# A change to a kernel

A Trainium2 kernel in Tile. Each change is traced through the code before it is run; then its result is given, and at the end why.

## The inputs

From the reference program:

~~~python
kernel_name = 'mk_decoder_preln_d1_seqx_r2_3ebc81'
~~~

The reference program's inputs, by name, type and shape:

~~~text
x: float32 [4, 2048, 512]
ctx_1024: float32 [4, 77, 512]
L0_attn_log_dt: float32 [64]
L0_attn_log_Lambda_real: float32 [64]
L0_attn_Lambda_imag: float32 [64]
L0_attn_V: complex64 [64, 64]
L0_attn_Vinv: complex64 [64, 64]
L0_xattn_Wq: float32 [512, 512]
L0_xattn_Wk: float32 [512, 512]
L0_xattn_Wv: float32 [512, 512]
L0_xattn_Wo: float32 [512, 512]
L0_ffn_W_exp: float32 [512, 2048]
L0_ffn_b_exp: float32 [2048]
L0_ffn_up_weights: float32 [11, 1024, 2, 2]
L0_ffn_up_bias: float32 [2048]
L0_ffn_down_weights: float32 [11, 1024, 2, 2]
L0_ffn_W_con: float32 [2048, 512]
L0_ffn_b_con: float32 [512]
L0_ffn_down_bias: float32 [512]
~~~

## The kernel

This version passes the check below.

~~~python
import math
from contextlib import ExitStack
import numpy as np
import concourse.bass as bass
import concourse.tile as tile
from concourse import mybir
from concourse.masks import make_identity
from concourse._compat import with_exitstack
F32 = mybir.dt.float32
I32 = mybir.dt.int32
AF = mybir.ActivationFunctionType
ALU = mybir.AluOpType
AX = mybir.AxisListType
P = 128
T, B, D = 4, 2048, 512
NS = 64
NK, NH, DH = 77, 16, 32
HID = 2048
NC = D // P
NB = HID // P
NU = B // P
HC = D + 1
LOW = 7
HIGH = 4
LN_EPS = 1e-5
MAGIC = 12582912.0
def _f32(v):
    return float(np.float32(v))
def _split(v, bits, n):
    out = []
    for _ in range(n - 1):
        m, e = math.frexp(v)
        s = math.ldexp(math.trunc(m * 2.0 ** bits), e - bits)
        out.append(s)
        v -= s
    return out + [_f32(v)]
def _exp(nc, pool, out, x, n):
    k = pool.tile([NS, n], F32, tag=f"exp_k{n}", name="exp_k")
    r = pool.tile([NS, n], F32, tag=f"exp_r{n}", name="exp_r")
    p = pool.tile([NS, n], F32, tag=f"exp_p{n}", name="exp_p")
    ki = pool.tile([NS, n], I32, tag=f"exp_i{n}", name="exp_i")
    nc.vector.tensor_scalar(k, x, 1.0 / math.log(2.0), MAGIC, ALU.mult, ALU.add)
    nc.vector.tensor_scalar(k, k, -MAGIC, None, ALU.add)
    nc.vector.tensor_scalar(k, k, -126.0, 127.0, ALU.max, ALU.min)
    hi, lo = _split(math.log(2.0), 12, 2)
    nc.vector.scalar_tensor_tensor(r, k, -hi, x, ALU.mult, ALU.add)
    nc.vector.scalar_tensor_tensor(r, k, -lo, r, ALU.mult, ALU.add)
    nc.vector.tensor_scalar(p, r, 1.0 / math.factorial(8), None, ALU.mult)
    for i in range(7, 0, -1):
        nc.vector.scalar_tensor_tensor(p, p, 1.0 / math.factorial(i), r, ALU.add, ALU.mult)
    nc.vector.tensor_scalar(k, k, 127.0, 8388608.0, ALU.add, ALU.mult)
    nc.vector.tensor_copy(ki, k)
    nc.vector.scalar_tensor_tensor(out, p, 1.0, ki.bitcast(F32), ALU.add, ALU.mult)
def _recurrence_taps(nc, pool, psum, ssm_vec, ssm_vt, ssm_vinv, gt):
    vec = pool.tile([NS, 3], F32, name="vec")
    vt = pool.tile([NS, 3, NS], F32, name="vt")
    pz = pool.tile([NS, 2, 2 * NS], F32, tag="pz", bufs=2, name="pz")
    nc.sync.dma_start(out=vec, in_=ssm_vec)
    nc.sync.dma_start(out=vt[:, 0:2, :], in_=ssm_vt)
    nc.sync.dma_start(out=pz, in_=ssm_vinv)
    e = pool.tile([NS, 2], F32, name="e")
    _exp(nc, pool, e, vec[:, 0:2], 2)
    dt = e[:, 0:1]
    th = pool.tile([NS, 2], F32, name="th")
    nc.vector.tensor_tensor(th[:, 0:1], e[:, 1:2], dt, ALU.mult)
    nc.vector.tensor_scalar(th[:, 0:1], th[:, 0:1], -1.0, None, ALU.mult)
    nc.vector.tensor_tensor(th[:, 1:2], vec[:, 2:3], dt, ALU.mult)
    mag = pool.tile([NS, 1], F32, name="mag")
    _exp(nc, pool, mag, th[:, 0:1], 1)
    k = pool.tile([NS, 1], F32, name="k")
    r = pool.tile([NS, 2], F32, name="r")
    nc.vector.tensor_scalar(k, th[:, 1:2], 0.5 / math.pi, MAGIC, ALU.mult, ALU.add)
    nc.vector.tensor_scalar(k, k, -MAGIC, None, ALU.add)
    prev = th[:, 1:2]
    for c in _split(2.0 * math.pi, 8, 5):
        nc.vector.scalar_tensor_tensor(r[:, 0:1], k, -c, prev, ALU.mult, ALU.add)
        prev = r[:, 0:1]
    nc.vector.tensor_scalar(r[:, 0:1], r[:, 0:1], -3.1415925, 3.1415925, ALU.max, ALU.min)
    nc.vector.tensor_scalar(r[:, 1:2], r[:, 0:1], 0.5, None, ALU.mult)
    sn = pool.tile([NS, 2], F32, name="sn")
    nc.scalar.activation(sn, r, AF.Sin)
    az = pool.tile([NS, 2], F32, name="az")
    nc.vector.tensor_tensor(az[:, 0:1], sn[:, 1:2], sn[:, 1:2], ALU.mult)
    nc.vector.tensor_scalar(az[:, 0:1], az[:, 0:1], -2.0, 1.0, ALU.mult, ALU.add)
    nc.vector.tensor_tensor(az[:, 0:1], az[:, 0:1], mag, ALU.mult)
    nc.vector.tensor_tensor(az[:, 1:2], sn[:, 0:1], mag, ALU.mult)
    nc.vector.tensor_scalar(vt[:, 2, :], vt[:, 1, :], -1.0, None, ALU.mult)
    nc.vector.tensor_scalar(pz, pz, dt, None, ALU.mult)
    nc.gpsimd.memset(gt, 0.0)
    for j in range(T):
        ps = psum.tile([P, 512], F32, tag="f", name="ps_g")
        nc.tensor.matmul(ps[:, 0:NS], lhsT=pz[:, 0, :], rhs=vt[:, 0, :], start=True, stop=False)
        nc.tensor.matmul(ps[:, 0:NS], lhsT=pz[:, 1, :], rhs=vt[:, 2, :], start=False, stop=True)
        for h in range(2):
            q = slice(h * NS, (h + 1) * NS)
            nc.vector.tensor_scalar(gt[q, j, q], ps[q, 0:NS], 2.0, None, ALU.mult)
        if j == T - 1:
            break
        rr = psum.tile([P, 512], F32, tag="f", name="ps_rr")[0:NS, 0 : 2 * NS]
        ri = psum.tile([P, 512], F32, tag="f", name="ps_ri")[0:NS, 0 : 2 * NS]
        nc.tensor.matmul(rr, lhsT=vt[:, 0, :], rhs=pz[:, 0, :], start=True, stop=False)
        nc.tensor.matmul(rr, lhsT=vt[:, 2, :], rhs=pz[:, 1, :], start=False, stop=True)
        nc.tensor.matmul(ri, lhsT=vt[:, 0, :], rhs=pz[:, 1, :], start=True, stop=False)
        nc.tensor.matmul(ri, lhsT=vt[:, 1, :], rhs=pz[:, 0, :], start=False, stop=True)
        nxt = pool.tile([NS, 2, 2 * NS], F32, tag="pz", bufs=2, name="pz_next")
        ti = pool.tile([NS, 2, 2 * NS], F32, tag="ti", name="ti")
        nc.vector.tensor_scalar(ti[:, 0, :], ri, az[:, 1:2], None, ALU.mult)
        nc.vector.scalar_tensor_tensor(nxt[:, 0, :], rr, az[:, 0:1], ti[:, 0, :], ALU.mult, ALU.subtract)
        nc.vector.tensor_scalar(ti[:, 1, :], rr, az[:, 1:2], None, ALU.mult)
        nc.vector.scalar_tensor_tensor(nxt[:, 1, :], ri, az[:, 0:1], ti[:, 1, :], ALU.mult, ALU.add)
        pz = nxt
def _keys_values(nc, psum, ctx_t, wk_t, wv_t, kbd, vsb, room):
    wk = room[:, 0, :].rearrange("p (c e) -> p c e", c=NC)
    wv = room[:, 1, :].rearrange("p (c e) -> p c e", c=NC)
    ct = room[:, 2, 0 : NC * T * NK].rearrange("p (c k) -> p c k", c=NC)
    nc.sync.dma_start(out=ct, in_=ctx_t.rearrange("(c p) k -> p c k", p=P))
    nc.sync.dma_start(out=wk, in_=wk_t.rearrange("(c p) e -> p c e", p=P))
    nc.sync.dma_start(out=wv, in_=wv_t.rearrange("(c p) e -> p c e", p=P))
    nc.gpsimd.memset(kbd, 0.0)
    for g in range(NC):
        ps = psum.tile([P, 512], F32, tag="h", name="ps_k")
        for c in range(NC):
            nc.tensor.matmul(ps[:, 0 : T * NK], lhsT=wk[:, c, g * P : (g + 1) * P], rhs=ct[:, c, :],
                             start=c == 0, stop=c == NC - 1)
        for j in range(4):
            q = slice(j * DH, (j + 1) * DH)
            nc.vector.tensor_copy(kbd[q, :, g, j * NK : (j + 1) * NK],
                                  ps[q, 0 : T * NK].rearrange("p (b k) -> p b k", b=T))
    for b in range(T):
        ps = psum.tile([P, 512], F32, tag="h", name="ps_v")
        for c in range(NC):
            nc.tensor.matmul(ps[0:NK, :], lhsT=ct[:, c, b * NK : (b + 1) * NK], rhs=wv[:, c, :],
                             start=c == 0, stop=c == NC - 1)
        nc.scalar.copy(vsb[:, b, :], ps[0:NK, :])
def _low_products(nc, low, transposed):
    e, off = low[:, 0 : 2 * NB], 2 * NB
    for s in range(1, LOW):
        n = 2 ** s
        w = low[:, off : off + NB * 2 * n]
        off += NB * 2 * n
        if transposed:
            v, old = w.rearrange("p (x c) -> p x c", c=2), e.unsqueeze(2).to_broadcast([P, NB * n, 2])
        else:
            v = w.rearrange("p (b r x) -> p b r x", b=NB, r=2)
            old = e.rearrange("p (b x) -> p b x", b=NB).unsqueeze(2).to_broadcast([P, NB, 2, n])
        nc.gpsimd.tensor_tensor(v, v, old, ALU.mult)
        e = w
    return e.rearrange("p (b x) -> p b x", b=NB)
def _high_products(nc, pool, high, by_end):
    e = None
    for q in range(HIGH):
        n = 2 ** q
        h = NB // (2 * n)
        new = pool.tile([P, NB, 2 * n], F32, tag=f"hp{q}", name=f"hp{q}")
        if by_end and q == HIGH - 1:
            v = new.rearrange("p (t l) (h f g) -> p h f g t l", h=h, f=2, t=2)
        else:
            v = new.rearrange("p (h f g) (t l) -> p h f g t l", h=h, f=2, t=2)
        for f in range(2):
            for to in range(2):
                c = high[:, q, :, 2 * to + f].rearrange("p (h l) -> p h l", h=h)
                if q == 0:
                    nc.gpsimd.tensor_copy(v[:, :, f, 0, to, :], c)
                    continue
                old = e.rearrange("p (h f g) l -> p h f g l", h=h, f=2)
                for i in range(h):
                    nc.gpsimd.tensor_tensor(v[:, i, f, :, to, :], old[:, i, f],
                                            c[:, i, :].unsqueeze(1).to_broadcast([P, n, n]), ALU.mult)
        e = new
    return e
def _regrouped(nc, pool, scratch, e, name):
    nc.sync.dma_start(out=scratch.rearrange("(b j) k -> j b k", j=P), in_=e)
    out = pool.tile([P, NB, NB], F32, tag="hp", bufs=2, name=name)
    nc.sync.dma_start(out=out, in_=scratch.rearrange("(p m) k -> p m k", m=NB))
    return out
def _prepare(nc, pool, banks, dram, ident, wexp_t, up_low, up_high, up_bias, dn_low, dn_high, wcon, wup, wdn, bias):
    sub = P // NB
    rows = dram.tile([HID, D], F32, name="rows_up")
    rows_dn = dram.tile([HID, D], F32, name="rows_dn")
    brow = dram.tile([2, HID], F32, name="brow")
    hscr = [dram.tile([HID, NB], F32, name=f"hscr{i}") for i in range(2)]
    t = wdn
    mask = pool.tile([P, sub], F32, name="mask")
    nc.vector.tensor_reduce(mask, ident.rearrange("p (b i) -> p i b", i=sub), AX.X, ALU.add)
    def evict(i, out, ps):
        if i % 2:
            nc.scalar.copy(out, ps)
        else:
            nc.vector.tensor_copy(out, ps)
    def diagonal(hp, m):
        bd = pool.tile([P, NB, sub], F32, tag="bd", bufs=3, name="bd")
        nc.gpsimd.tensor_tensor(bd, hp[:, m, :].unsqueeze(2).to_broadcast([P, NB, sub]),
                                mask.unsqueeze(1).to_broadcast([P, NB, sub]), ALU.mult)
        return bd.rearrange("p b i -> p (b i)")
    low = pool.tile([P, NB * 2 * (P - 1)], F32, tag="lowc", name="low_up")
    high = pool.tile([P, HIGH, NB // 2, 4], F32, tag="highc", bufs=2, name="high_up")
    ub = pool.tile([P, NB], F32, name="ub")
    b1 = pool.tile([P, NB], F32, name="b1")
    b2 = pool.tile([P, NB], F32, name="b2")
    nc.sync.dma_start(out=low, in_=up_low)
    nc.sync.dma_start(out=high, in_=up_high)
    nc.sync.dma_start(out=ub, in_=up_bias)
    src = wexp_t.rearrange("(b p) d -> p b d", p=P)
    nc.sync.dma_start(out=b1, in_=src[:, :, D])
    for i in range(4):
        nc.sync.dma_start(out=t[:, 4 * i : 4 * i + 4, :], in_=src[:, 4 * i : 4 * i + 4, 0:D])
    yield
    e = _low_products(nc, low, False)
    hp = _regrouped(nc, pool, hscr[0], _high_products(nc, pool, high, False), "hp_up")
    yield
    pb = banks()
    for b in range(NB):
        ps = banks()
        nc.tensor.matmul(ps, lhsT=e[:, b, :], rhs=t[:, b, :], start=True, stop=True)
        nc.tensor.matmul(pb[:, b : b + 1], lhsT=e[:, b, :], rhs=b1[:, b : b + 1], start=True, stop=True)
        evict(b, t[:, b, :], ps)
        nc.sync.dma_start(out=rows[b * P : (b + 1) * P, :], in_=t[:, b, :])
        if b % 4 == 3:
            yield
    nc.vector.tensor_copy(b1, pb[:, 0:NB])
    nc.sync.dma_start(out=brow[0, :].rearrange("(b p) -> p b", p=P), in_=b1)
    nc.sync.dma_start(out=b2, in_=brow[0, :].rearrange("(p m) -> p m", m=NB))
    back = rows.rearrange("(p m) d -> p m d", m=NB)
    for i in range(4):
        nc.sync.dma_start(out=t[:, 4 * i : 4 * i + 4, :], in_=back[:, 4 * i : 4 * i + 4, :])
    high = pool.tile([P, HIGH, NB // 2, 4], F32, tag="highc", bufs=2, name="high_dn")
    nc.sync.dma_start(out=high, in_=dn_high)
    yield
    hp_dn = _regrouped(nc, pool, hscr[1], _high_products(nc, pool, high, True), "hp_dn")
    low = pool.tile([P, NB * 2 * (P - 1)], F32, tag="lowc", name="low_dn")
    nc.sync.dma_start(out=low, in_=dn_low)
    e = _low_products(nc, low, True)
    yield
    pb = banks()
    for m in range(NB):
        bd = diagonal(hp, m)
        ps = banks().rearrange("p (c k) -> p c k", c=NC)
        for c in range(NC):
            nc.tensor.matmul(ps[:, c, :], lhsT=t[:, m, c * P : (c + 1) * P], rhs=bd, start=True, stop=True)
        nc.tensor.matmul(pb[:, m : m + 1], lhsT=bd, rhs=b2[:, m : m + 1], start=True, stop=True)
        evict(m, wup.rearrange("p c (k m) -> p m c k", m=NB)[:, m], ps)
        if m % 4 == 3:
            yield
    nc.vector.tensor_copy(b2, pb[:, 0:NB])
    nc.sync.dma_start(out=brow[1, :].rearrange("(p m) -> p m", m=NB), in_=b2)
    nc.sync.dma_start(out=b1, in_=brow[1, :].rearrange("(b p) -> p b", p=P))
    nc.vector.tensor_tensor(bias, b1, ub, ALU.add)
    src = wcon.rearrange("(p m) d -> p m d", m=NB)
    for i in range(4):
        nc.sync.dma_start(out=t[:, 4 * i : 4 * i + 4, :], in_=src[:, 4 * i : 4 * i + 4, :])
    yield
    for m in range(NB):
        ps = banks()
        nc.tensor.matmul(ps, lhsT=diagonal(hp_dn, m), rhs=t[:, m, :], start=True, stop=True)
        evict(m, t[:, m, :], ps)
        nc.sync.dma_start(out=rows_dn.rearrange("(p m) d -> p m d", m=NB)[:, m, :], in_=t[:, m, :])
        if m % 4 == 3:
            yield
    src = rows_dn.rearrange("(b p) d -> p b d", p=P)
    for i in range(4):
        nc.sync.dma_start(out=t[:, 4 * i : 4 * i + 4, :], in_=src[:, 4 * i : 4 * i + 4, :])
    yield
    for b in range(NB):
        ps = banks()
        nc.tensor.matmul(ps, lhsT=e[:, b, :], rhs=t[:, b, :], start=True, stop=True)
        evict(b, wdn[:, b, :], ps)
        if b % 4 == 3:
            yield
@with_exitstack
def kernel_body(ctx: ExitStack, tc: tile.TileContext, x, ctx_t, ssm_vec, ssm_vt, ssm_vinv, wq_t, wk_t, wv_t,
                        wo_t, wexp_t, up_low, up_high, up_bias, dn_low, dn_high, wcon, b_con, down_bias, out):
    nc = tc.nc
    const = ctx.enter_context(tc.tile_pool(name="const", bufs=1))
    xpool = ctx.enter_context(tc.tile_pool(name="x", bufs=2))
    work = ctx.enter_context(tc.tile_pool(name="work", bufs=2))
    small = ctx.enter_context(tc.tile_pool(name="small", bufs=2))
    dram = ctx.enter_context(tc.tile_pool(name="dram", bufs=1, space=bass.MemoryType.DRAM))
    psum = ctx.enter_context(tc.tile_pool(name="psum", bufs=2, space=bass.MemoryType.PSUM))
    psum_y = ctx.enter_context(tc.tile_pool(name="psum_y", bufs=1, space=bass.MemoryType.PSUM))
    ident = const.tile([P, P], F32, name="ident")
    gt = const.tile([P, T, P], F32, name="gt")
    kbd = const.tile([P, T, NC, 4 * NK], F32, name="kbd")
    vsb = const.tile([NK, T, D], F32, name="vsb")
    wq = const.tile([P, NC, D], F32, name="wq")
    wo = const.tile([P, NC, D], F32, name="wo")
    wup = const.tile([P, NC, HID], F32, name="wup")
    wdn = const.tile([P, NB, D], F32, name="wdn")
    hbias = const.tile([P, NB], F32, name="hbias")
    ybias = const.tile([P, D], F32, name="ybias")
    make_identity(nc, ident)
    def load_x(u):
        xt = xpool.tile([P, T, D], F32, tag="xt", name=f"xt{u}")
        nc.sync.dma_start(out=xt, in_=x[:, u * P : (u + 1) * P, :].rearrange("t p d -> p t d"))
        return xt
    def norm_stats(xt):
        st = small.tile([P, T, 6], F32, tag="st", name="st")
        mv = small.tile([P, T, 2], F32, tag="mv", name="mv")
        for t in range(T):
            nc.vector.bn_stats(st[:, t, :], xt[:, t, :])
            nc.vector.bn_aggr(mv[:, t, :], st[:, t, :])
        v = small.tile([P, T], F32, tag="v", name="v")
        vi = small.tile([P, T], I32, tag="vi", name="vi")
        y = small.tile([P, T], F32, tag="y", name="y")
        w = small.tile([P, T], F32, tag="w", name="w")
        nc.vector.tensor_scalar(v, mv[:, :, 1], LN_EPS, None, ALU.add)
        nc.vector.tensor_scalar(vi, v.bitcast(I32), 1, None, ALU.logical_shift_right)
        nc.vector.tensor_scalar(y.bitcast(I32), vi, -1.0, 1597463007.0, ALU.mult, ALU.add)
        nc.vector.tensor_scalar(v, v, -0.5, None, ALU.mult)
        for _ in range(3):
            nc.vector.tensor_tensor(w, y, v, ALU.mult)
            nc.vector.tensor_tensor(w, w, y, ALU.mult)
            nc.vector.scalar_tensor_tensor(y, w, 1.5, y, ALU.add, ALU.mult)
        return mv, y
    def norm_step(xt, mv, y, t, xnt):
        xn = work.tile([P, D], F32, tag="xn", name="xn")
        nc.vector.tensor_scalar(xn, xt[:, t, :], mv[:, t, 0:1], y[:, t : t + 1], ALU.subtract, ALU.mult)
        ps = psum.tile([P, NC, P], F32, tag="f", name="ps_t")
        for c in range(NC):
            nc.tensor.transpose(ps[:, c, :], xn[:, c * P : (c + 1) * P], ident)
        nc.scalar.copy(xnt[:, :, t, :], ps)
    def normed(xt, res):
        mv, y = norm_stats(xt)
        xnt = work.tile([P, NC, T, P], F32, tag="xnt", bufs=2, name="xnt")
        for t in range(T):
            norm_step(xt, mv, y, t, xnt)
            yield
        res.append(xnt)
    def front(u, xt, res):
        got = []
        yield from normed(xt, got)
        xnt = got.pop()
        for c in range(NC):
            ps = psum.tile([P, T, P], F32, tag="f", name="ps_s")
            for s in range(T):
                nc.tensor.matmul(ps[:, s:T, :], lhsT=xnt[:, c, s, :], rhs=gt[:, 0 : T - s, :],
                                 start=s == 0, stop=s == T - 1)
            xc = xt[:, :, c * P : (c + 1) * P]
            nc.vector.tensor_tensor(xc, ps, xc, ALU.add)
            yield
        yield from normed(xt, got)
        xnt = got.pop()
        qt = work.tile([P, NC, T, P], F32, tag="qt", bufs=1, name="qt")
        for g in range(NC):
            ps = psum.tile([P, T, P], F32, tag="f", name="ps_q")
            for c in range(NC):
                nc.tensor.matmul(ps, lhsT=wq[:, c, g * P : (g + 1) * P], rhs=xnt[:, c, :, :],
                                 start=c == 0, stop=c == NC - 1)
            nc.scalar.copy(qt[:, g, :, :], ps)
            yield
        probs = [None] * T
        for t in range(T + 1):
            if t < T:
                pr = work.tile([P, NH, NK], F32, tag="pr", name="pr")
                for g in range(NC):
                    ps = psum.tile([P, 512], F32, tag="f", name="ps_sc")
                    nc.tensor.matmul(ps[:, 0 : 4 * NK], lhsT=qt[:, g, t, :], rhs=kbd[:, t, g, :], start=True, stop=True)
                    sc = ps[:, 0 : 4 * NK].rearrange("p (j k) -> p j k", j=4)
                    mx = small.tile([P, 4], F32, tag="mx", bufs=4, name="mx")
                    pg = pr[:, 4 * g : 4 * g + 4, :]
                    nc.vector.tensor_reduce(mx, sc, AX.X, ALU.max)
                    nc.vector.tensor_tensor(pg, sc, mx.unsqueeze(2).to_broadcast([P, 4, NK]), ALU.subtract)
                    nc.scalar.activation(pg, pg, AF.Exp, scale=1.0 / math.sqrt(DH))
                sm = small.tile([P, NH], F32, tag="sm", name="sm")
                nc.vector.tensor_reduce(sm, pr, AX.X, ALU.add)
                nc.vector.reciprocal(sm, sm)
                nc.gpsimd.tensor_tensor(pr, pr, sm.unsqueeze(2).to_broadcast([P, NH, NK]), ALU.mult)
                probs[t] = pr
                yield
            if t == 0:
                continue
            pr, tt = probs[t - 1], t - 1
            po = psum.tile([P, NC, P], F32, tag="f", name="ps_o")
            for g in range(NC):
                pt_ps = psum.tile([P, 4, P], F32, tag="f", name="ps_pt")
                for j in range(4):
                    nc.tensor.transpose(pt_ps[0:NK, j, :], pr[:, 4 * g + j, :], ident)
                pt = work.tile([NK, 4, P], F32, tag="pt", bufs=3, name="pt")
                if g % 2:
                    nc.scalar.copy(pt, pt_ps[0:NK])
                else:
                    nc.vector.tensor_copy(pt, pt_ps[0:NK])
                for j in range(4):
                    h = 4 * g + j
                    nc.tensor.matmul(po[j * DH : (j + 1) * DH, g, :], lhsT=vsb[:, tt, h * DH : (h + 1) * DH],
                                     rhs=pt[:, j, :], start=True, stop=True, tile_position=(0, j * DH))
            ot = work.tile([P, NC, P], F32, tag="ot", name="ot")
            nc.vector.tensor_copy(ot, po)
            yield
            ps = psum.tile([P, D], F32, tag="f", name="ps_w")
            for g in range(NC):
                nc.tensor.matmul(ps, lhsT=ot[:, g, :], rhs=wo[:, g, :], start=g == 0, stop=g == NC - 1)
            nc.vector.tensor_tensor(xt[:, tt, :], ps, xt[:, tt, :], ALU.add)
            yield
        yield from normed(xt, got)
        nc.gpsimd.tensor_tensor(xt, xt, ybias.unsqueeze(1).to_broadcast([P, T, D]), ALU.add)
        res.append((u, xt, got.pop()))
    def feed_forward(u, xt, xnt, other):
        acc = [psum_y.tile([P, D], F32, tag=f"y{t}", name=f"ps_y{t}") for t in range(T)]
        def down(b, ht):
            for t in range(T):
                nc.tensor.matmul(acc[t], lhsT=ht[:, t, :], rhs=wdn[:, b, :], start=b == 0, stop=b == NB - 1)
        ht = None
        for b in range(NB):
            ps = psum.tile([P, T, P], F32, tag="h", name="ps_h")
            for c in range(NC):
                nc.tensor.matmul(ps, lhsT=wup[:, c, b * P : (b + 1) * P], rhs=xnt[:, c, :, :],
                                 start=c == 0, stop=c == NC - 1)
            if ht is not None:
                down(b - 1, ht)
            ht = ffn.tile([P, T, P], F32, tag="ht", bufs=3, name="ht")
            nc.scalar.activation(ht, ps, AF.Gelu, bias=hbias[:, b : b + 1])
            for _ in range(2):
                next(other, None)
        down(NB - 1, ht)
        for t in range(T):
            yo = ffn.tile([P, D], F32, tag="yo", name="yo")
            nc.vector.tensor_tensor(yo, acc[t], xt[:, t, :], ALU.add)
            nc.sync.dma_start(out=out[t, u * P : (u + 1) * P, :], in_=yo)
        for _ in other:
            pass
    turn = [0]
    def banks():
        turn[0] = (turn[0] + 1) % (T + 2)
        if turn[0] < T:
            return psum_y.tile([P, D], F32, tag=f"y{turn[0]}", name="ps_p")
        return psum.tile([P, D], F32, tag="h", name="ps_p")
    xts = {0: load_x(0)}
    ready = []
    with tc.tile_pool(name="prep", bufs=1) as pool:
        _recurrence_taps(nc, pool, psum, ssm_vec, ssm_vt, ssm_vinv, gt)
        prep = _prepare(nc, pool, banks, dram, ident, wexp_t, up_low, up_high, up_bias, dn_low, dn_high, wcon,
                        wup, wdn, hbias)
        next(prep)
        _keys_values(nc, psum, ctx_t, wk_t, wv_t, kbd, vsb, wup)
        nc.sync.dma_start(out=wq, in_=wq_t.rearrange("(c p) e -> p c e", p=P))
        nc.sync.dma_start(out=wo, in_=wo_t.rearrange("(c p) e -> p c e", p=P))
        db = pool.tile([P, D], F32, name="db")
        nc.sync.dma_start(out=ybias, in_=b_con.partition_broadcast(P))
        nc.sync.dma_start(out=db, in_=down_bias.partition_broadcast(P))
        nc.gpsimd.tensor_tensor(ybias, ybias, db, ALU.add)
        xts[1] = load_x(1)
        first = front(0, xts.pop(0), ready)
        for _ in prep:
            next(first, None)
        for _ in first:
            pass
    ffn = ctx.enter_context(tc.tile_pool(name="ffn", bufs=2))
    for u in range(NU):
        other = front(u + 1, xts.pop(u + 1), ready) if u + 1 < NU else iter(())
        feed_forward(*ready.pop(0), other)
        if u + 2 < NU:
            xts[u + 2] = load_x(u + 2)
def _low_coefs(w, transposed):
    part = np.arange(P)
    out = []
    order = range(LOW - 1, -1, -1) if transposed else range(LOW)
    for s in order:
        n = 2 ** s
        ws = w[s].reshape(NB, P // (2 * n), n, 2, 2)
        bit = (part >> s) & 1
        if transposed:
            got = ws[:, :, part & (n - 1)]
            got = got[:, :, part, bit]
            got = got.transpose(2, 0, 1, 3)
        else:
            got = ws[:, part >> (s + 1)]
            got = got.transpose(1, 4, 0, 3, 2)[part, bit]
        out.append(got.reshape(P, -1))
    return np.ascontiguousarray(np.concatenate(out, axis=1))
def _high_coefs(w):
    return np.ascontiguousarray(w[LOW:].reshape(HIGH, NB // 2, P, 4).transpose(2, 0, 1, 3))
def _layout(i):
    i = {k: np.asarray(v) for k, v in i.items()}
    v = np.ascontiguousarray(i["L0_attn_V"]).view(np.float32).reshape(NS, NS, 2)
    vinv = np.ascontiguousarray(i["L0_attn_Vinv"]).view(np.float32).reshape(NS, NS, 2).transpose(0, 2, 1)
    up, dn = i["L0_ffn_up_weights"], i["L0_ffn_down_weights"]
    arrays = {
        "x": i["x"],
        "ctx_t": i["ctx_1024"].transpose(2, 0, 1).reshape(D, T * NK),
        "ssm_vec": np.stack([i["L0_attn_log_dt"], i["L0_attn_log_Lambda_real"], i["L0_attn_Lambda_imag"]], axis=1),
        "ssm_vt": v.transpose(1, 2, 0),
        "ssm_vinv": np.concatenate([vinv, vinv], axis=2),
        "wq_t": i["L0_xattn_Wq"].T,
        "wk_t": i["L0_xattn_Wk"].T,
        "wv_t": i["L0_xattn_Wv"].T,
        "wo_t": i["L0_xattn_Wo"].T,
        "wexp_t": np.concatenate([i["L0_ffn_W_exp"].T, i["L0_ffn_b_exp"][:, None]], axis=1),
        "up_low": _low_coefs(up, False),
        "up_high": _high_coefs(up),
        "up_bias": i["L0_ffn_up_bias"].reshape(NB, P).T,
        "dn_low": _low_coefs(dn, True),
        "dn_high": _high_coefs(dn),
        "wcon": i["L0_ffn_W_con"],
        "b_con": i["L0_ffn_b_con"],
        "down_bias": i["L0_ffn_down_bias"],
    }
    return {k: np.ascontiguousarray(a) for k, a in arrays.items()}
def kernel(**inputs):
    import concourse.bacc as _bacc
    from concourse.bass_utils import run_bass_kernel_spmd as _run
    nc = _bacc.Bacc("TRN2", target_bir_lowering=False, num_devices=1)
    arrays, args = {}, []
    for name, a in _layout(inputs).items():
        arrays[f"in_{name}"] = a
        args.append(nc.dram_tensor(f"in_{name}", a.shape, mybir.dt.from_np(a.dtype), kind="ExternalInput").ap())
    args.append(nc.dram_tensor("out_0", (T, B, D), F32, kind="ExternalOutput").ap())
    with tile.TileContext(nc) as tc:
        kernel_body(tc, *args)
    r = _run(nc, [arrays], core_ids=[0])
    return r.results[0]["out_0"]
~~~

## The check

Each version is built for the chip and then run in the instruction-level simulator with its race detector on. The run must end, and the outputs must be finite and agree with the reference within bounds. A version can fail by a data race, a semaphore race, a deadlock, NaN or inf, wrong values, a read of memory that it has not written, or a refusal by the build. The simulator fills memory that was never written with NaN and refuses most reads of bytes that still belong to an earlier tile. Tile gives a tile its slot at its first write; tiles of one tag take their slots in the order in which the code first writes them, while other ready work may be reordered; a deadlock over slots is found when the kernel is built.

## Change 1, to the kernel above

~~~diff
--- before.py
+++ after.py
@@ -92,8 +92,9 @@
         nc.tensor.matmul(ps[:, 0:NS], lhsT=pz[:, 0, :], rhs=vt[:, 0, :], start=True, stop=False)
         nc.tensor.matmul(ps[:, 0:NS], lhsT=pz[:, 1, :], rhs=vt[:, 2, :], start=False, stop=True)
         for h in range(2):
-            q = slice(h * NS, (h + 1) * NS)
-            nc.vector.tensor_scalar(gt[q, j, q], ps[q, 0:NS], 2.0, None, ALU.mult)
+            if j + h < T:
+                q = slice(h * NS, (h + 1) * NS)
+                nc.vector.tensor_scalar(gt[q, j + h, :], ps[q, 0:NS], 2.0, None, ALU.mult)
         if j == T - 1:
             break
         rr = psum.tile([P, 512], F32, tag="f", name="ps_rr")[0:NS, 0 : 2 * NS]
@@ -188,7 +189,7 @@
         else:
             nc.vector.tensor_copy(out, ps)
     def diagonal(hp, m):
-        bd = pool.tile([P, NB, sub], F32, tag="bd", bufs=3, name="bd")
+        bd = pool.tile([P, NB, sub], F32, tag="bd", bufs=2, name="bd")
         nc.gpsimd.tensor_tensor(bd, hp[:, m, :].unsqueeze(2).to_broadcast([P, NB, sub]),
                                 mask.unsqueeze(1).to_broadcast([P, NB, sub]), ALU.mult)
         return bd.rearrange("p b i -> p (b i)")
@@ -278,7 +279,7 @@
     psum = ctx.enter_context(tc.tile_pool(name="psum", bufs=2, space=bass.MemoryType.PSUM))
     psum_y = ctx.enter_context(tc.tile_pool(name="psum_y", bufs=1, space=bass.MemoryType.PSUM))
     ident = const.tile([P, P], F32, name="ident")
-    gt = const.tile([P, T, P], F32, name="gt")
+    gt = const.tile([P, T, NS], F32, name="gt")
     kbd = const.tile([P, T, NC, 4 * NK], F32, name="kbd")
     vsb = const.tile([NK, T, D], F32, name="vsb")
     wq = const.tile([P, NC, D], F32, name="wq")
@@ -325,15 +326,33 @@
             norm_step(xt, mv, y, t, xnt)
             yield
         res.append(xnt)
+    def normed_pairs(xt, res):
+        mv, y = norm_stats(xt)
+        xpt = work.tile([P, T // 2, D // NS, P], F32, tag="xnt", bufs=2, name="xpt")
+        for i in range(T // 2):
+            xn = work.tile([P, D // NS, 2, NS], F32, tag="xp", bufs=1, name="xp")
+            for k in range(2):
+                t = 2 * i + k
+                nc.vector.tensor_scalar(xn[:, :, k, :], xt[:, t, :].rearrange("p (f n) -> p f n", n=NS),
+                                        mv[:, t, 0:1], y[:, t : t + 1], ALU.subtract, ALU.mult)
+            for h in range(2):
+                ps = psum.tile([P, NC, P], F32, tag="f", name="ps_t")
+                for f in range(NC):
+                    nc.tensor.transpose(ps[:, f, :], xn[:, NC * h + f, :, :].rearrange("p k n -> p (k n)"), ident)
+                nc.scalar.copy(xpt[:, i, NC * h : NC * h + NC, :], ps)
+            yield
+            yield
+        res.append(xpt)
     def front(u, xt, res):
         got = []
-        yield from normed(xt, got)
-        xnt = got.pop()
+        yield from normed_pairs(xt, got)
+        xpt = got.pop()
         for c in range(NC):
             ps = psum.tile([P, T, P], F32, tag="f", name="ps_s")
-            for s in range(T):
-                nc.tensor.matmul(ps[:, s:T, :], lhsT=xnt[:, c, s, :], rhs=gt[:, 0 : T - s, :],
-                                 start=s == 0, stop=s == T - 1)
+            for f in range(P // NS):
+                for i in range(T // 2):
+                    nc.tensor.matmul(ps[:, 2 * i : T, f * NS : (f + 1) * NS], lhsT=xpt[:, i, c * (P // NS) + f, :],
+                                     rhs=gt[:, 0 : T - 2 * i, :], start=i == 0, stop=i == T // 2 - 1)
             xc = xt[:, :, c * P : (c + 1) * P]
             nc.vector.tensor_tensor(xc, ps, xc, ALU.add)
             yield
@@ -374,7 +393,7 @@
                 pt_ps = psum.tile([P, 4, P], F32, tag="f", name="ps_pt")
                 for j in range(4):
                     nc.tensor.transpose(pt_ps[0:NK, j, :], pr[:, 4 * g + j, :], ident)
-                pt = work.tile([NK, 4, P], F32, tag="pt", bufs=3, name="pt")
+                pt = work.tile([NK, 4, P], F32, tag="pt", name="pt")
                 if g % 2:
                     nc.scalar.copy(pt, pt_ps[0:NK])
                 else:
@@ -434,7 +453,7 @@
         _keys_values(nc, psum, ctx_t, wk_t, wv_t, kbd, vsb, wup)
         nc.sync.dma_start(out=wq, in_=wq_t.rearrange("(c p) e -> p c e", p=P))
         nc.sync.dma_start(out=wo, in_=wo_t.rearrange("(c p) e -> p c e", p=P))
-        db = pool.tile([P, D], F32, name="db")
+        db = wup[:, 3, 0:D]
         nc.sync.dma_start(out=ybias, in_=b_con.partition_broadcast(P))
         nc.sync.dma_start(out=db, in_=down_bias.partition_broadcast(P))
         nc.gpsimd.tensor_tensor(ybias, ybias, db, ALU.add)
~~~

### Trace

1. The hunks, in order.
- Taps: the write becomes `gt[q, j + h, :]` under `j + h < T`. It touches `gt` and the tag "f" tile `ps_g`.
- `bd`: bufs 3 to 2 in pool "prep".
- `gt`: shape [128, 4, 128] to [128, 4, 64].
- New `normed_pairs`: `xpt` [128, 2, 8, 128] on tag "xnt", `xp` [128, 8, 2, 64] on a new tag with bufs=1, and `ps_t` on tag "f".
- `front`: the mixing matmuls now loop over f and i into `ps_s` [128, 4, 128], with `start=i == 0`.
- `pt`: bufs 3 to the pool's 2.
- `db`: now the view `wup[:, 3, 0:D]`.

2. The taps. `pz` holds Vinv twice along its 128 columns, so `ps[0:64, 0:NS]` and `ps[64:128, 0:NS]` both hold G_j.
- h=0 writes `gt[0:64, j, :]` for j=0..3.
- h=1 writes `gt[64:128, j+1, :]` for j=0..2 and skips j=3.
- `gt[64:128, 0, :]` keeps the zero from `nc.gpsimd.memset(gt, 0.0)`.

The lower half of slot m is G_m and the upper half is G_(m-1), or zero at m=0. Both operands are [64, 64] on the same partitions, and every byte of `gt` has a writer.

3. `normed_pairs` shapes. The output `xn[:, :, k, :]` is [128, 8, 64], and so is the rearranged `xt[:, t, :]`. k=0 and k=1 together fill `xp`. For h=1, f=3 the transpose reads block 7, a contiguous (k n) run of 128, and yields partition k·64+n by 128 tokens. `xpt[:, i, 4h:4h+4, :]` is [128, 4, 128], like `ps`. Over i=0,1 and h=0,1 all of `xpt` is written before `res.append(xpt)`. Its size is 2·8·128·4 = 8192 bytes, equal to `xnt` (4·4·128·4), so the tag does not grow.

4. The intended arithmetic. Pair i contributes, at time t = 2i+m, x_(2i)·G_m + x_(2i+1)·G_(m-1). That equals G_(t-2i) on x_(2i) and G_(t-2i-1) on x_(2i+1), and the zero half removes x_(2i+1) at t = 2i. For c=3, f=1 the block index is 7, which is features 448..511, matching columns 64..127 of `xc` at c=3. The shapes agree: i=0 gives out [128, 4, 64] with rhs `gt[:, 0:4, :]`, 256 columns. i=1 gives out [128, 2, 64] with rhs `gt[:, 0:2, :]`. The sums are right if accumulation holds.

5. Does the second `start=True` in one bank spoil the first group? `ps_s` is 512 fp32, one bank. The Trainium skill, "PSUM — Partial Sum Buffer", states that a first matmul clears the written-bits of the whole bank on the quadrants it writes but not the data, and that two groups open together in one bank and quadrant cannot both use the flag. The Trainium skill, "TensorE: Matmul & The Clock Gate", states that matmuls start and end in program order. In code order:
- f=0, i=0: clears all bits, writes columns t·128+0..63 for t=0..3 and sets those bits.
- f=0, i=1: columns 256..319 and 384..447 have their bits set, so it adds. Group f=0 is closed.
- f=1, i=0: clears all bits, keeps the f=0 data, and writes t·128+64..127.
- f=1, i=1: adds onto 320..383 and 448..511.

With f outside and i inside, the groups are not open together.

6. Could Tile issue f=1, i=0 before f=0, i=1? The operand `xpt[:, 0, ...]` is ready earlier than `xpt[:, 1, ...]`, and the two outputs are disjoint columns. That order would turn the f=0 add into an overwrite. Both instructions write the same tile and bank, and Tile gives two TensorE instructions on one bank queue order. The dependency logic itself is not printed, so a small risk remains. All 512 columns are written before `tensor_tensor(xc, ps, xc, ALU.add)` reads them, and that instruction has one PSUM input. The output view `ps[:, 2*i:T, f*NS:(f+1)*NS]` has contiguous runs of 64 and stays inside one bank.

7. Slots for `xp`, bufs=1. The i=1 write needs the eight transposes of i=0 to finish. Those need "f" slots, which are freed by `nc.scalar.copy`. That copy needs an "xnt" slot for `xpt`.
- In front(u+1), `feed_forward(u)` holds one "xnt" slot and `xpt` takes the other, released by the second norm's `xnt` after the previous front's q matmuls.
- The second norm's `xnt` reuses the `xpt` slot after the last `ps_s` matmul, which comes earlier in code.
- The third `xnt` reuses that slot after the q matmuls.

There are still three allocations per front and at most two live. The yields number 2·2 = 4, as in `normed`, so the interleave does not shift. No cycle forms.

8. `pt` with two slots. `po` holds one "f" slot from g=0, and `pt_ps` cycles through the other. The copy into `pt` at g=2 needs the slot of g=0. Its readers are the four g=0 matmuls, which need only `po` and `pt` of g=0, both earlier in code. g=3 waits on the g=1 matmuls in the same way. The next t starts after all four readers are coded, so the chain always advances.

9. `bd` with two slots. `diagonal(hp, 2)` waits on the five matmuls of m=0, which are coded earlier and need only a bank from `banks()`. At m=15 it waits on m=13. In the down loop each `bd` has one reader, the matmul on its own line. Only overlap is lost.

10. `db` inside `wup`. `_keys_values` uses `room[:, 0]`, `room[:, 1]` and `room[:, 2, 0:1232]`, so chunk 3 is free. The DMA `out=db` writes `wup[:, 3, 0:512]`, and the GpSimd add reads it with both inputs in SBUF. The next writer is `evict(m, wup.rearrange(...)[:, m], ps)`, which is traced after the add because only `next(prep)` has run by then. It is a write after a read on one pool tile, which Tile tracks. Over m=0..15 the evicts cover every c, k and m, so chunk 3 is fully overwritten before `feed_forward` reads it.

11. SBUF, bytes per partition. The changes are `gt` −1024, `xp` +4096 and `pt` −2048 in the lasting pools, and `bd` −512 and `db` −2048 in "prep". The prep phase shrinks by 1536. The later phase grows by 1024, but there "prep" has closed. "prep" held `lowc` alone at 16·2·127·4 = 16256 bytes plus the hp, high, pz and vt tiles, while "ffn" takes 3·2048 + 2·2048 = 10240. The peak is the prep phase, and it falls. PSUM tags and sizes are unchanged.

12. Weighing. No read of unwritten bytes, slot cycle or space overflow was found, and the pair arithmetic reproduces the causal sum. The riskiest new access is the `start=True` matmul of f=1 into the bank that holds f=0's sums. It is closed by the nesting `for f in range(P // NS):` outside `for i in range(T // 2):`, together with same-bank queue order. Wrong values from a reordering, or a builder check on the strided output, remain possible but are not shown by the printed lines. The forecast is a pass.

Verdict before the run: it passes the check (chance of passing: 77 in 100).

### Result

The version deadlocked.

~~~text
DeadlockException: Deadlock detected!
Tile xt2_2104 (needed by I-2105, InstDMACopy from kernel.py::294) is waiting for a slot of tag 'xt' of pool 'x' (bufs=2); all of that tag's slots are held by xt0_89, xt1_311.
Tile ps_p_625 (needed by I-626, InstMatmult from kernel.py::240) is waiting for a slot of tag 'y0' of pool 'psum_y' (bufs=1); all of that tag's slots are held by ps_p_571.
Tile bd_730 (needed by I-731, InstTensorTensor from kernel.py::193) is waiting for a slot of tag 'bd' (without tag= or offset=, a tile's tag is its name) of pool 'prep' (bufs=2); all of that tag's slots are held by bd_623, bd_713.
If the tiles on a line above must be live at the same time, raise bufs= for their tag or give some of them another tag.
  line 526, in kernel: with tile.TileContext(nc) as tc:
~~~

## Trying a fix

Step 9 counted wrongly. In the second `pb` loop of `_prepare`, `pb` is the 18th `banks()` call and takes "y0" (ps_p_571). The `ps` of m=5 (ps_p_625) and of m=11 want "y0" too. `pb` is freed only by `tensor_copy(b2, ...)`, after sixteen `pb` matmuls that each read their own `bd`. So bd_623 (m=5) stays held, and bd_713 (m=11) behind it. With `bufs=2`, bd_730 (m=12) finds no slot, `pb` never completes and nothing moves. The xt2 line is a consequence: xt0 is never finished. The change's `bufs=2` on `bd` set it off. A repair must supply a third slot, through which m=12 to m=15 pass. Restoring that one line does so and leaves the bank rotation alone. The loop with `hp_dn` has no long-lived bank.

~~~diff
--- before.py
+++ after.py
@@ -190,5 +190,5 @@
             nc.vector.tensor_copy(out, ps)
     def diagonal(hp, m):
-        bd = pool.tile([P, NB, sub], F32, tag="bd", bufs=2, name="bd")
+        bd = pool.tile([P, NB, sub], F32, tag="bd", bufs=3, name="bd")
         nc.gpsimd.tensor_tensor(bd, hp[:, m, :].unsqueeze(2).to_broadcast([P, NB, sub]),
                                 mask.unsqueeze(1).to_broadcast([P, NB, sub]), ALU.mult)
~~~

With three slots, m=5 and m=11 hold two and the third serves the rest, so all `pb` matmuls run, `b2` is copied and "y0" becomes free. The extra slot costs 512 bytes per partition; the prep phase still stays 1024 bytes below the passing kernel. The deadlock may have hidden a fault in the new pair matmuls, where two `start=True` groups share a bank and rely on their order. That is the main remaining risk; a pass is likely. Chance of passing: 89 in 100.

The patched version passed the check.

The run confirms that the third `bd` slot ends the deadlock with `pt` at two slots and the pair matmuls kept, their `start=True` order included; it was not run on a chip. The patch cures the fault for the check and gives up the 512 bytes saved on `bd`. No slot is spare. The try says that a repair "must supply a third slot", which is too strict: a repair may instead remove the clash of m=5 and m=11 with `pb`. A tag of its own for `pb` would need a ninth PSUM bank, and the two slots each of "f" and "h" with "y0" to "y3" already take all eight. Letting `banks()` skip the tag of `pb` inside that loop would need no further bank; no run tested it.

## Why change 1 failed

The deciding rule is that a tile holds its slot until its last reader has run, and that a later tile of the same tag waits while all slots of the tag are held. It is Tile's slot rule; the count of trips comes from the code. Before the change the same `pb` clash stood in the passing kernel, and the third `bd` slot protected these lines. The cycle over the slots is real for any order of the ready work.

On a chip. The build stops while the instructions are being ordered, so no program exists and nothing reaches a chip.

The trace in hindsight. Step 9 went wrong. It says the matmuls of m=0 "need only a bank from `banks()`" and ends "Only overlap is lost." It assumed that a bank always comes free, and it never ran `turn[0]` by hand. The step tested m=2 and m=15 and skipped the trips where the rotation returns to `pb`'s tag. "At m=15 it waits on m=13" is false, because m=12 never gets a slot. Step 12's finding of no slot cycle falls with it. Step 7 also names the wrong release, though without harm: in the code's order the "xnt" slot that `xpt` takes is freed by the q matmuls of the previous front only for u=0. From u=1 on, the third `xnt` of that front has taken this slot, and `xpt` takes the one freed by the last `wup` matmuls of `feed_forward(u-1)`.

The byte counts of step 11 recount correctly. The `start=True` risk of steps 5 and 6 was not the fault. The patched version keeps those lines and passes, which settles nothing about the chip. Step 8's reasoning stands: the patched version restores only `bd`, and `pt` passes with two slots.

To carry over. When `bufs` of a tag is lowered, check for every trip which other slots the tile's readers need, and run any rotating allocator such as `banks()` by hand. Count the tiles that stay live behind a slot held across the whole loop, and confirm that one slot is left to cycle.
